# A change to a kernel

A Trainium2 kernel in Tile. Each change is traced through the code before it is run; then its result is given, and at the end why.

## The reference

~~~python
import numpy as np
import jax
import jax.numpy as jnp
def _softmax(x, axis=-1):
    return jax.nn.softmax(x, axis=axis)
def _gelu(x):
    return jax.nn.gelu(x, approximate=True)
def _silu(x):
    return jax.nn.silu(x)
def _sigmoid(x):
    return jax.nn.sigmoid(x)
def _layernorm(x, axis=-1, eps=1e-05):
    m = jnp.mean(x, axis=axis, keepdims=True)
    v = jnp.var(x, axis=axis, keepdims=True)
    return (x - m) / jnp.sqrt(v + eps)
def _scatter_add(tgt, idx, src, axis=0):
    return tgt.at[idx].add(src)
def _segment_sum(src, seg, n):
    return jax.ops.segment_sum(src, seg, n)
kernel_name = 'mk_sandwich_d1_jaxref_r8_c21502'
def setup_inputs(seed: int=0):
    np.random.seed(seed)
    _w = jnp.asarray
    def _L0_attn_setup():
        import jax, jax.numpy as jnp
        import numpy as np
        Q_DIM = 512
        N_HEADS = 32
        HEAD_DIM = 128
        INNER = N_HEADS * HEAD_DIM
        EPS = 1e-06
        def rms_norm(x, w):
            xf = x.astype(jnp.float32)
            var = jnp.mean(xf * xf, axis=-1, keepdims=True)
            return (w.astype(jnp.float32) * xf * jax.lax.rsqrt(var + EPS)).astype(x.dtype)
        key = jax.random.key(seed)
        ks = jax.random.split(key, 12)
        s = 1.0 / np.sqrt(Q_DIM)
        return {'hidden_states': jax.random.normal(ks[0], (2, 256, Q_DIM), dtype=jnp.float32), 'Wq': jax.random.normal(ks[1], (Q_DIM, INNER), dtype=jnp.float32) * s, 'bq': jnp.zeros((INNER,), dtype=jnp.float32), 'Wk': jax.random.normal(ks[2], (Q_DIM, INNER), dtype=jnp.float32) * s, 'bk': jnp.zeros((INNER,), dtype=jnp.float32), 'Wv': jax.random.normal(ks[3], (Q_DIM, INNER), dtype=jnp.float32) * s, 'bv': jnp.zeros((INNER,), dtype=jnp.float32), 'Wo': jax.random.normal(ks[4], (INNER, Q_DIM), dtype=jnp.float32) * s, 'bo': jnp.zeros((Q_DIM,), dtype=jnp.float32), 'gq': jnp.ones((INNER,), dtype=jnp.float32), 'gk': jnp.ones((INNER,), dtype=jnp.float32)}
    _L0_attn_in = _L0_attn_setup()
    def _L0_ffn_setup():
        import jax, jax.numpy as jnp
        import numpy as np
        MAX_THRESHOLD = 1.0 / 8.0
        SCALING = 32.0 / 16.0
        key = jax.random.key(seed)
        ks = jax.random.split(key, 8)
        B_, S, D, O, E, R = (4, 256, 512, 512, 8, 16)
        sd = 1.0 / np.sqrt(D)
        return {'x': jax.random.normal(ks[0], (B_, S, D), jnp.float32), 'W_base': jax.random.normal(ks[1], (O, D), jnp.float32) * sd, 'b_base': jax.random.normal(ks[2], (O,), jnp.float32) * 0.01, 'W_gate': jax.random.normal(ks[3], (E, D), jnp.float32) * sd, 'W_thr': jax.random.normal(ks[4], (1, D), jnp.float32) * sd, 'b_thr': jax.random.normal(ks[5], (1,), jnp.float32) * 0.01, 'A': jax.random.normal(ks[6], (E, R, D), jnp.float32) * sd, 'B': jax.random.normal(ks[7], (O,), jnp.float32)[None, :, None] * jnp.zeros((E, O, R), jnp.float32) + jax.random.normal(jax.random.fold_in(key, 7), (E, O, R), jnp.float32) * (1.0 / np.sqrt(R))}
    _L0_ffn_in = _L0_ffn_setup()
    _d = {'L0_attn_hidden_states': _L0_attn_in['hidden_states'], 'L0_attn_Wq': _L0_attn_in['Wq'], 'L0_attn_bq': _L0_attn_in['bq'], 'L0_attn_Wk': _L0_attn_in['Wk'], 'L0_attn_bk': _L0_attn_in['bk'], 'L0_attn_Wv': _L0_attn_in['Wv'], 'L0_attn_bv': _L0_attn_in['bv'], 'L0_attn_Wo': _L0_attn_in['Wo'], 'L0_attn_bo': _L0_attn_in['bo'], 'L0_attn_gq': _L0_attn_in['gq'], 'L0_attn_gk': _L0_attn_in['gk'], 'L0_ffn_W_base': _L0_ffn_in['W_base'], 'L0_ffn_b_base': _L0_ffn_in['b_base'], 'L0_ffn_W_gate': _L0_ffn_in['W_gate'], 'L0_ffn_W_thr': _L0_ffn_in['W_thr'], 'L0_ffn_b_thr': _L0_ffn_in['b_thr'], 'L0_ffn_A': _L0_ffn_in['A'], 'L0_ffn_B': _L0_ffn_in['B']}
    _x0 = _d['L0_attn_hidden_states']
    _d['L0_attn_hidden_states'] = jax.random.normal(jax.random.fold_in(jax.random.key(seed), 1), (2, 512, 512), dtype=_x0.dtype)
    del _x0
    return _d
def reference(L0_attn_hidden_states, L0_attn_Wq, L0_attn_bq, L0_attn_Wk, L0_attn_bk, L0_attn_Wv, L0_attn_bv, L0_attn_Wo, L0_attn_bo, L0_attn_gq, L0_attn_gk, L0_ffn_W_base, L0_ffn_b_base, L0_ffn_W_gate, L0_ffn_W_thr, L0_ffn_b_thr, L0_ffn_A, L0_ffn_B):
    def _L0_attn_ref(hidden_states, Wq, bq, Wk, bk, Wv, bv, Wo, bo, gq, gk):
        import jax, jax.numpy as jnp
        import numpy as np
        Q_DIM = 512
        N_HEADS = 32
        HEAD_DIM = 128
        INNER = N_HEADS * HEAD_DIM
        EPS = 1e-06
        def rms_norm(x, w):
            xf = x.astype(jnp.float32)
            var = jnp.mean(xf * xf, axis=-1, keepdims=True)
            return (w.astype(jnp.float32) * xf * jax.lax.rsqrt(var + EPS)).astype(x.dtype)
        B, S, _ = hidden_states.shape
        q = hidden_states @ Wq + bq
        k = hidden_states @ Wk + bk
        v = hidden_states @ Wv + bv
        q = rms_norm(q, gq)
        k = rms_norm(k, gk)
        q = q.reshape(B, S, N_HEADS, HEAD_DIM).transpose(0, 2, 1, 3)
        k = k.reshape(B, S, N_HEADS, HEAD_DIM).transpose(0, 2, 1, 3)
        v = v.reshape(B, S, N_HEADS, HEAD_DIM).transpose(0, 2, 1, 3)
        scale = 1.0 / np.sqrt(HEAD_DIM)
        attn = jnp.einsum('bhqd,bhkd->bhqk', q.astype(jnp.float32), k.astype(jnp.float32)) * scale
        attn = jax.nn.softmax(attn, axis=-1)
        out = jnp.einsum('bhqk,bhkd->bhqd', attn, v.astype(jnp.float32))
        out = out.transpose(0, 2, 1, 3).reshape(B, S, INNER).astype(hidden_states.dtype)
        return out @ Wo + bo
    def _L0_ffn_ref(x, W_base, b_base, W_gate, W_thr, b_thr, A, B):
        import jax, jax.numpy as jnp
        import numpy as np
        MAX_THRESHOLD = 1.0 / 8.0
        SCALING = 32.0 / 16.0
        base = jnp.einsum('bsd,od->bso', x, W_base) + b_base
        D = x.shape[-1]
        xf = x.reshape(-1, D)
        gate_logits = jax.nn.softmax(xf @ W_gate.T, axis=-1)
        thresholds = jax.nn.sigmoid(xf @ W_thr.T + b_thr) * MAX_THRESHOLD
        adapted = gate_logits - thresholds
        selected = (adapted >= 0).astype(x.dtype)
        weights = adapted * selected
        wsum = jnp.sum(weights, axis=-1, keepdims=True)
        wsum = jnp.where(wsum == 0, jnp.ones_like(wsum), wsum)
        weights = weights / wsum
        h = jnp.einsum('nd,erd->ner', xf, A)
        moe = jnp.einsum('ner,ne,eor->no', h, weights, B) * SCALING
        out = base + moe.reshape(base.shape)
        return out
    x = L0_attn_hidden_states
    x = x + _layernorm(_L0_attn_ref(_layernorm(x, axis=-1), L0_attn_Wq, L0_attn_bq, L0_attn_Wk, L0_attn_bk, L0_attn_Wv, L0_attn_bv, L0_attn_Wo, L0_attn_bo, L0_attn_gq, L0_attn_gk), axis=-1)
    x = x + _layernorm(_L0_ffn_ref(_layernorm(x, axis=-1), L0_ffn_W_base, L0_ffn_b_base, L0_ffn_W_gate, L0_ffn_W_thr, L0_ffn_b_thr, L0_ffn_A, L0_ffn_B), axis=-1)
    return x
_drawn_inputs = setup_inputs
def setup_inputs(seed=0):
    import zlib
    import numpy as np
    out = dict(_drawn_inputs(seed))
    spreads = {'L0_attn_bq': (0.0, 0.1),
     'L0_attn_bk': (0.0, 0.8),
     'L0_attn_bv': (0.0, 0.1),
     'L0_attn_bo': (0.0, 0.1),
     'L0_attn_gq': (1.0, 0.2),
     'L0_attn_gk': (1.0, 0.2)}
    factors = {'L0_ffn_b_base': 8.0}
    for name, (base, spread) in spreads.items():
        noise = np.random.default_rng([zlib.crc32(name.encode()), seed]).standard_normal(out[name].shape)
        drawn = base * np.exp(spread * noise) if base else spread * noise
        out[name] = jnp.asarray(drawn.astype(out[name].dtype))
    for name, factor in factors.items():
        out[name] = (out[name] * factor).astype(out[name].dtype)
    return out
~~~

## The kernel

This version passes the check below.

~~~python
from contextlib import ExitStack
import concourse.bass as bass
import concourse.tile as tile
from concourse import mybir
from concourse.bass import ts
from concourse.bass_isa import ReduceOp
from concourse._compat import with_exitstack
F32 = mybir.dt.float32
AF = mybir.ActivationFunctionType
ALU = mybir.AluOpType
AX = mybir.AxisListType
P = 128
S = 512
D = 512
H = 32
INNER = H * P
NT = S // P
NK = D // P
GH = 4
E, R = 8, 16
ET = mybir.EngineType
BANKS = (("ps", ("ps", "ps", "ps")), ("o", ("aux", "aux")), ("aux", ("ps", "aux", "aux")))
IN_ORDER = {ET.PE, ET.DVE, ET.Activation, ET.Pool}
LN_EPS = 1e-5
RMS_EPS = 1e-6
@with_exitstack
def kernel_body(ctx: ExitStack, tc: tile.TileContext, x, wq, wk, wv, wo, vecs, rows, wbase, gates, bexp, out):
    nc = tc.nc
    B = x.shape[0]
    N = H * B
    const = ctx.enter_context(tc.tile_pool(name="const", bufs=1))
    xpool = ctx.enter_context(tc.tile_pool(name="xpool", bufs=B * NT // 2))
    npool = ctx.enter_context(tc.tile_pool(name="npool", bufs=B * NK))
    ypool = ctx.enter_context(tc.tile_pool(name="ypool", bufs=6))
    upool = ctx.enter_context(tc.tile_pool(name="upool", bufs=7))
    vpool = ctx.enter_context(tc.tile_pool(name="vpool", bufs=4))
    qpool = ctx.enter_context(tc.tile_pool(name="qpool", bufs=5))
    kpool = ctx.enter_context(tc.tile_pool(name="kpool", bufs=5))
    opool = ctx.enter_context(tc.tile_pool(name="opool", bufs=16))
    spool = ctx.enter_context(tc.tile_pool(name="spool", bufs=3))
    tmp = ctx.enter_context(tc.tile_pool(name="tmp", bufs=4))
    wpool = ctx.enter_context(tc.tile_pool(name="wpool", bufs=2))
    hpool = ctx.enter_context(tc.tile_pool(name="hpool", bufs=3))
    gpool = ctx.enter_context(tc.tile_pool(name="gpool", bufs=2))
    small = ctx.enter_context(tc.tile_pool(name="small", bufs=4))
    psum = ctx.enter_context(tc.tile_pool(name="psum", bufs=4, space=bass.MemoryType.PSUM))
    dram = ctx.enter_context(tc.tile_pool(name="dram", bufs=1, space=bass.MemoryType.DRAM))
    def tt(name):
        return tmp.tile([P, 512], F32, tag="tmp", name=name)
    def wide(name):
        return spool.tile([P, NT, 512], F32, tag="wide", name=name)
    turn_of = [0]
    def pt(name, tag=None):
        if tag is None:
            tag = ("ps", "aux")[turn_of[0] % 2]
            turn_of[0] += 1
        return psum.tile([P, 512], F32, tag=tag, name=name)
    def load_x(b, name):
        halves = [xpool.tile([P, 2, D], F32, tag="x", name=f"{name}{b}_{u}") for u in range(NT // 2)]
        xts = [halves[t // 2][:, t % 2, :] for t in range(NT)]
        for t in range(NT):
            (nc.sync, nc.scalar)[b].dma_start(out=xts[t], in_=x[b, ts(t, P), :])
        return xts
    def load_w(src, name):
        w = wpool.tile([P, 4, 512], F32, tag="w", name=name)
        nc.sync.dma_start(out=w, in_=src.rearrange("(c p) f -> p c f", p=P))
        return w
    xs = [load_x(b, "x") for b in range(B)]
    wq0 = load_w(wq[:, ts(0, GH * P)], "w_q0")
    ones = const.tile([P, P], F32, tag="ones", name="ones")
    nc.vector.memset(ones, 1.0)
    epst = const.tile([P, 3], F32, tag="epst", name="epst")
    nc.gpsimd.memset(epst[:, 0:1], LN_EPS)
    nc.gpsimd.memset(epst[:, 1:2], RMS_EPS)
    nc.gpsimd.memset(epst[:, 2:3], P * RMS_EPS)
    root = const.tile([P, 1], F32, tag="root", name="root")
    nc.scalar.activation(root, epst[:, 0:1], AF.Sqrt)
    count = tt("count")
    nc.vector.tensor_tensor_scan(count[:, 0:32], ones[:, 0:32], ones[:, 0:32], 0.0, ALU.add, ALU.mult)
    nc.vector.transpose(count[:, 32:64], count[:, 0:32])
    same = const.tile([P, 4, 32], F32, tag="same", name="same")
    nc.vector.tensor_tensor(
        same,
        count[:, 0:32].unsqueeze(1).to_broadcast([P, 4, 32]),
        count[:, 32:64].unsqueeze(1).to_broadcast([P, 4, 32]),
        ALU.is_equal,
    )
    ident = const.tile([P, P], F32, tag="ident", name="ident")
    nc.vector.memset(ident, 0.0)
    for i in range(4):
        nc.vector.tensor_copy(ident[ts(i, 32), ts(i, 32)], same[ts(i, 32), i, :])
    vec = const.tile([P, 5, H], F32, tag="vec", name="vec")
    nc.sync.dma_start(out=vec, in_=vecs)
    bq, bk, bv = (vec[:, i, :] for i in range(3))
    row = const.tile([P, 2 * D + 1], F32, tag="row", name="row")
    bo_b, bbase_b, bthr = row[:, 0:D], row[:, D : 2 * D], row[:, 2 * D : 2 * D + 1]
    nbthr = const.tile([P, 1], F32, tag="nbthr", name="nbthr")
    def norms(srcs, name):
        waiting = []
        def ready():
            i, mv, rs = waiting.pop(0)
            nc.vector.reciprocal(rs, rs)
            shift = small.tile([P, 1], F32, tag="shift", name=f"shift_{name}_{i}")
            nc.vector.scalar_tensor_tensor(shift, mv[:, 0:1], -1.0, rs, ALU.mult, ALU.mult)
            return i, rs, shift
        for i, src in enumerate(srcs):
            st = small.tile([P, 6], F32, tag="st", name=f"st_{name}_{i}")
            mv = small.tile([P, 2], F32, tag="mv", name=f"mv_{name}_{i}")
            nc.vector.bn_stats(st, src)
            nc.vector.bn_aggr(mv, st)
            rs = small.tile([P, 1], F32, tag="rs", name=f"rs_{name}_{i}")
            nc.scalar.activation(rs, mv[:, 1:2], AF.Sqrt, bias=epst[:, 0:1], scale=1.0)
            waiting.append((i, mv, rs))
            if i > 0:
                yield ready()
        yield ready()
    def norm_transposed(tiles, name, tag):
        n = wide(f"n_{name}")
        pss = [pt(f"nt_{name}_{c}", tag) for c in range(NK)]
        for i, rs, shift in norms(tiles, name):
            nc.scalar.activation(n[:, i, :], tiles[i], AF.Identity, bias=shift, scale=rs)
            for c in range(NK):
                nc.tensor.transpose(pss[c][:, ts(i, P)], n[:, i, ts(c, P)], ident)
        def tiles_of():
            outs = []
            for c in range(NK):
                o = npool.tile([P, 512], F32, tag="nT", name=f"nT_{name}_{c}")
                if c % 2 == 0:
                    nc.vector.tensor_copy(o, pss[c])
                else:
                    nc.scalar.copy(o, pss[c])
                outs.append(o)
            return outs
        return tiles_of
    def token_sums(xTs):
        (b11, b21), (b12, b22) = ((xT[0:2], xT[2:4]) for xT in xTs)
        t1, t2, t3, t4 = (xpool.tile([P, 2, 512], F32, tag="x", name=f"t{i + 1}") for i in range(4))
        for c in range(2):
            nc.vector.tensor_tensor(t1[:, c], b12[c], b11[c], ALU.subtract)
            nc.vector.tensor_tensor(t2[:, c], b22[c], t1[:, c], ALU.subtract)
            nc.vector.tensor_tensor(t3[:, c], b22[c], b12[c], ALU.subtract)
            nc.vector.tensor_tensor(t4[:, c], b21[c], t2[:, c], ALU.subtract)
        return [[t[:, c] for c in range(2)] for t in (t1, t2, t3, t4)]
    def weight_sums(w, name):
        a11, a12, a21, a22 = w[:, 0:2, 0:256], w[:, 2:4, 0:256], w[:, 0:2, 256:512], w[:, 2:4, 256:512]
        pairs = [vpool.tile([P, 4, 256], F32, tag="v", name=f"s{i}_{name}") for i in range(2)]
        s1, s2, s3, s4 = out = [t[:, i : i + 2] for t in pairs for i in (0, 2)]
        nc.gpsimd.tensor_tensor(s1, a21, a22, ALU.add)
        nc.gpsimd.tensor_tensor(s2, s1, a11, ALU.subtract)
        nc.gpsimd.tensor_tensor(s3, a11, a21, ALU.subtract)
        nc.gpsimd.tensor_tensor(s4, a12, s2, ALU.subtract)
        return [a11, a12, a22] + out
    def project(xTs, sums, w_src, bias, step, name, pools, keep, accs, parts, between=lambda: None):
        G = H // GH
        begun = set()
        parts = {0: parts}
        opened = {}
        two = range(2)
        def load_next(g):
            if g < G:
                parts[g] = weight_sums(load_w(w_src[:, ts(g, GH * P)], f"w_{name}{g}"), f"{name}{g}")
        def product(g, i, a, x, j, tag=None):
            ps = pt(f"p{i}_{name}{g}_{j}", tag)
            for c in range(2):
                nc.tensor.matmul(ps, a[:, c, ts(j, P)], x[c], start=(c == 0), stop=(c == 1))
            return ps
        def column(v, g, j):
            return v[:, g * GH + j : g * GH + j + 1]
        def tile_of(what, g, j):
            return opool.tile([P, 512], F32, tag="o", name=f"{what}_{name}{g}_{j}")
        def head(g, b, j):
            pool, tag = pools[j // 2 if len(pools) > 1 else 0]
            return pool.tile([P, 512], F32, tag=tag, name=f"{name}{b}_{g * GH + j}")
        def keep_it(o, g, b, j):
            h = g * GH + j
            if b not in begun:
                begun.add(b)
                nc.scalar.activation(accs[b], o, AF.Square)
            else:
                sq = tt(f"sq_{name}{b}_{h}")
                nc.scalar.activation(sq, o, AF.Square)
                nc.gpsimd.tensor_tensor(accs[b], accs[b], sq, ALU.add)
            nc.sync.dma_start(out=keep[b, h], in_=o)
        def open_chunk(g, tag=None):
            a11, a12 = parts[g][0:2]
            ps1 = [product(g, 1, a11, xTs[0][0:2], j, tag) for j in two]
            ps2 = [product(g, 2, a12, xTs[0][2:4], j, tag) for j in two]
            u1 = opened[g] = [tile_of("u1", g, j) for j in two]
            def leave():
                for j in two:
                    nc.scalar.activation(u1[j], ps1[j], AF.Identity, bias=column(bias, g, j), scale=1.0)
                for j in two:
                    o = head(g, 0, j)
                    nc.vector.tensor_tensor(o, ps2[j], u1[j], ALU.add)
                    keep_it(o, g, 0, j)
            return leave
        if len(xTs) < B:
            load_next(1)
            leave = open_chunk(0, "ps")
            second = norm_transposed(xs[1], "a1", "aux")
            leave()
            xTs.append(second())
            leave = open_chunk(1, "ps")
            sums.extend(token_sums(xTs))
            leave()
        t1, t2, t3, t4 = sums
        for g in range(G):
            if g + 1 not in parts:
                load_next(g + 1)
            a11, a12, a22, s1, s2, s3, s4 = parts.pop(g)
            if g not in opened:
                parts[g] = (a11, a12)
                open_chunk(g)()
                del parts[g]
            u1 = opened.pop(g)
            between()
            u2 = [tile_of("u2", g, j) for j in two]
            for j in two:
                ps = product(g, 6, s2, t2, j)
                nc.vector.tensor_tensor(u2[j], ps, u1[j], ALU.add)
            between()
            u3 = [tile_of("u3", g, j) for j in two]
            for j in two:
                ps = product(g, 7, s3, t3, j)
                nc.vector.scalar_tensor_tensor(u3[j], ps, column(step, g, j), u2[j], ALU.add, ALU.add)
            between()
            for j in two:
                ps = product(g, 4, a22, t4, j)
                o = head(g, 0, j + 2)
                nc.vector.tensor_tensor(o, ps, u3[j], ALU.add)
                keep_it(o, g, 0, j + 2)
            between()
            for j in two:
                ps = product(g, 5, s1, t1, j)
                o = head(g, 1, j + 2)
                nc.vector.tensor_tensor(o, ps, u3[j], ALU.add)
                nc.vector.tensor_tensor(u2[j], ps, u2[j], ALU.add)
                keep_it(o, g, 1, j + 2)
            between()
            for j in two:
                ps = product(g, 3, s4, xTs[1][2:4], j)
                o = head(g, 1, j)
                nc.vector.tensor_tensor(o, ps, u2[j], ALU.add)
                keep_it(o, g, 1, j)
            yield g
    def attention():
        xTs = [norm_transposed(xs[0], "a0", "aux")()]
        gqk = const.tile([P, H], F32, tag="gqk", name="gqk")
        rqs = [ypool.tile([P, 512], F32, tag="y", name=f"rq{b}") for b in range(B)]
        rks = [const.tile([P, NT], F32, tag=f"rk{b}", name=f"rk{b}") for b in range(B)]
        keptq = dram.tile([B, H, P, 512], F32, tag="q", name="keptq")
        keptk = dram.tile([B, H, P, 512], F32, tag="k", name="keptk")
        G = GH * B
        NG = H // GH
        accq = [ypool.tile([P, 512], F32, tag="y", name=f"accq{b}") for b in range(B)]
        acck = [ypool.tile([P, 512], F32, tag="y", name=f"acck{b}") for b in range(B)]
        steps = const.tile([P, 2, H], F32, tag="steps", name="steps")
        keptw = dram.tile([NG // 2, 4, 2, P, 512], F32, tag="w", name="keptw")
        wvq = wv.rearrange("(k c p) (q f) -> k c p q f", p=P, c=2, f=512)
        def value_sums(p, c):
            a11, a12, a21, a22 = ws = [kpool.tile([P, 512], F32, tag="k", name=f"a{i}_v{p}_{c}") for i in range(4)]
            for w, (q, k) in zip(ws, ((0, 0), (0, 1), (1, 0), (1, 1))):
                nc.sync.dma_start(out=w, in_=wvq[k, c, :, 2 * p + q, :])
            s1, s3, s4 = a22, a21, a12
            s2 = kpool.tile([P, 512], F32, tag="k", name=f"s2_v{p}_{c}")
            nc.gpsimd.tensor_tensor(s1, a21, a22, ALU.add)
            nc.gpsimd.tensor_tensor(s2, s1, a11, ALU.subtract)
            nc.gpsimd.tensor_tensor(s3, a11, a21, ALU.subtract)
            nc.gpsimd.tensor_tensor(s4, a12, s2, ALU.subtract)
            for i, w in enumerate((s1, s2, s3, s4)):
                nc.sync.dma_start(out=keptw[p, i, c], in_=w)
        WG = NG - 2
        keptwo = dram.tile([WG, 2, P, 2, 512], F32, tag="wo", name="keptwo")
        woq = wo.rearrange("(g j k p) f -> g k p j f", j=2, k=2, p=P)
        wo_halves = {}
        def load_halves(g):
            pool, tag = ((hpool, "h"), (gpool, "g"))[g % 2]
            wo_halves[g] = [pool.tile([P, 2, 512], F32, tag=tag, name=f"wo{g}_{k}") for k in range(2)]
            for k in range(2):
                nc.sync.dma_start(out=wo_halves[g][k], in_=woq[g, k])
        def output_sums(g):
            of = wo_halves[g]
            (b11, b12), (b21, b22) = ([w[:, :, ts(e, 256)] for e in range(2)] for w in of)
            nc.vector.tensor_tensor(b11, b12, b11, ALU.subtract)
            nc.vector.tensor_tensor(b12, b22, b12, ALU.subtract)
            nc.vector.tensor_tensor(b22, b22, b11, ALU.subtract)
            nc.vector.tensor_tensor(b21, b22, b21, ALU.subtract)
            for k in range(2):
                nc.sync.dma_start(out=keptwo[g, k], in_=of[k])
        keptqs = dram.tile([B, H, P, 512], F32, tag="qs", name="keptqs")
        scale_steps = []
        def scale_some():
            for _ in range(2):
                if scale_steps:
                    scale_steps.pop(0)()
        def scalings():
            fours = {}
            def four_of(n):
                g, b = divmod(n, B)
                q4 = fours[n] = wide(f"q4_{b}_{g}")
                nc.sync.dma_start(out=q4, in_=keptq[b, ts(g, GH)].rearrange("h p f -> p h f"))
            def scaled(n, j):
                g, b = divmod(n, B)
                q, h = fours[n][:, j, :], g * GH + j
                nc.vector.scalar_tensor_tensor(q, q, gqk[:, h : h + 1], rqs[b], ALU.mult, ALU.mult)
                nc.sync.dma_start(out=keptqs[b, h], in_=q)
                if j == GH - 1 and n + 3 < NG * B:
                    four_of(n + 3)
            for n in range(3):
                four_of(n)
            return [lambda n=n, j=j: scaled(n, j) for n in range(NG * B) for j in range(GH)]
        for i in range(2):
            of, to = (v.rearrange("p (g j) -> p g j", j=GH) for v in (vec[:, i, :], steps[:, i, :]))
            nc.vector.tensor_tensor(to[:, :, 0:2], of[:, :, 2:4], of[:, :, 0:2], ALU.subtract)
        sums4 = []
        for g in project(xTs, sums4, wq, bq, steps[:, 0, :], "q", [(qpool, "q")], keptq, accq, weight_sums(wq0, "q0")):
            if g == 0:
                nc.sync.dma_start(out=row, in_=rows.partition_broadcast(P))
            if g == 2:
                nc.vector.tensor_scalar(nbthr, bthr, -1.0, None, ALU.mult)
                nc.vector.tensor_tensor(gqk, vec[:, 3, :], vec[:, 4, :], ALU.mult)
            if g == NG - 2:
                k_parts = weight_sums(load_w(wk[:, ts(0, GH * P)], "w_k0"), "k0")
            value_sums(g // 2, g % 2)
            if 0 < g <= WG:
                output_sums(g - 1)
            if g < WG:
                load_halves(g)
        for g in project(xTs, sums4, wk, bk, steps[:, 1, :], "k", [(kpool, "k"), (upool, "u")], keptk, acck, k_parts, between=scale_some):
            if g == 0:
                for b in range(B):
                    ssq = pt(f"ssq{b}")
                    nc.tensor.matmul(ssq, ones, accq[b], start=True, stop=True)
                    nc.scalar.activation(rqs[b], ssq, AF.Sqrt, bias=epst[:, 1:2], scale=1.0 / INNER)
                    nc.vector.reciprocal(rqs[b], rqs[b])
                scale_steps.extend(scalings())
        def key_scales(b):
            ssk = pt(f"ssk{b}")
            for t in range(NT):
                nc.tensor.matmul(ssk[:, t : t + 1], acck[b][:, ts(t, P)], ones[:, 0:1], start=True, stop=True)
            nc.scalar.activation(rks[b], ssk[:, 0:NT], AF.Sqrt, bias=epst[:, 2:3], scale=float(P) / INNER)
            nc.vector.reciprocal(rks[b], rks[b])
        vs, wos = {}, {}
        def load_wo(g):
            wos[g] = []
            for k in range(2):
                w = hpool.tile([P, 2, 512], F32, tag="h", name=f"wo{g}_{k}")
                nc.sync.dma_start(out=w, in_=wo[ts(2 * g + k, 2 * P), :].rearrange("(j p) f -> p j f", p=P))
                wos[g] += [w[:, j, :] for j in range(2)]
        keptv = dram.tile([B, H // GH, NT, P, 512], F32, tag="v", name="keptv")
        def values():
            t1, t2, t3, t4 = sums4
            (b11, b21), (_, b22) = ((xT[0:2], xT[2:4]) for xT in xTs)
            def weights(p, i):
                w = hpool.tile([P, 2, 512], F32, tag="h", name=f"w{i}_v{p}")
                if i in (1, 2, 4):
                    q, k = ((0, 0), (0, 1), None, (1, 1))[i - 1]
                    nc.sync.dma_start(out=w, in_=wvq[k, :, :, 2 * p + q, :].rearrange("c p f -> p c f"))
                else:
                    nc.sync.dma_start(out=w, in_=keptw[p, {5: 0, 6: 1, 7: 2, 3: 3}[i]].rearrange("c p f -> p c f"))
                return w
            order = ((1, b11), (2, b21), (6, t2), (7, t3), (4, t4), (5, t1), (3, b22))
            todo = [(p, tiles, i, x) for p in range(NG // 2) for tiles in ((0, 1), (2, 3)) for i, x in order]
            ws = [weights(p, i) for p, _, i, _ in todo[0:2]]
            u1, u2, u3 = {}, {}, {}
            for n, (p, tiles, i, x) in enumerate(todo):
                w = ws.pop(0)
                if n + 2 < len(todo):
                    ws.append(weights(todo[n + 2][0], todo[n + 2][2]))
                for t in tiles:
                    ps = bank("aux")
                    for c in range(2):
                        nc.tensor.matmul(ps, x[c][:, ts(t, P)], w[:, c, :], start=(c == 0), stop=(c == 1))
                    def tile_of(what):
                        return upool.tile([P, 512], F32, tag="u", name=f"{what}_v{p}_{t}")
                    def exits(i=i, p=p, t=t, ps=ps, tile_of=tile_of):
                        def keep(b, half, u):
                            o = tile_of(f"o{b}{half}")
                            nc.vector.tensor_tensor(o, ps, u, ALU.add)
                            nc.sync.dma_start(out=keptv[b, 2 * p + half, t], in_=o)
                        if i == 1:
                            u1[t] = tile_of("u1")
                            nc.scalar.copy(u1[t], ps)
                        elif i == 2:
                            keep(0, 0, u1[t])
                        elif i == 6:
                            u2[t] = u1[t]
                            nc.vector.tensor_tensor(u2[t], ps, u1[t], ALU.add)
                        elif i == 7:
                            u3[t] = tile_of("u3")
                            nc.vector.tensor_tensor(u3[t], ps, u2[t], ALU.add)
                        elif i == 4:
                            keep(0, 1, u3[t])
                        elif i == 5:
                            keep(1, 1, u3[t])
                            nc.vector.tensor_tensor(u2[t], ps, u2[t], ALU.add)
                        else:
                            keep(1, 0, u2[t])
                    yield exits
        def fetch_v(b, c):
            v = vpool.tile([P, NT, 256], F32, tag="v", name=f"v{b}_{c}")
            src = keptv[b, c // 2].rearrange("t p f -> p t f")
            nc.sync.dma_start(out=v, in_=src[:, :, ts(c % 2, 256)])
            vs[b, c] = v
        qs, kk = {}, {}
        def fetch(i):
            h, b = divmod(i, B)
            k = kpool.tile([P, 512], F32, tag="k", name=f"kh{b}_{h}")
            nc.sync.dma_start(out=k, in_=keptk[b, h])
            q = qpool.tile([P, 512], F32, tag="q", name=f"qh{b}_{h}")
            nc.sync.dma_start(out=q, in_=keptqs[b, h])
            qs[i], kk[i] = q, k
        ss, ms = {}, {}
        banks = {tag: [pt(f"{tag}_{n}", of) for n, of in enumerate(tags)] for tag, tags in BANKS}
        pending = []
        def bank(tag):
            tile = banks[tag].pop(0)
            banks[tag].append(tile)
            while any(of is tile for of, _ in pending):
                pending.pop(0)[1]()
            return tile
        def leaves(work):
            pending.append((banks["aux"][-1], work))
        def scores(i):
            h, b = divmod(i, B)
            s = wide(f"s{b}_{h}")
            for k in range(NT):
                ps = bank("ps")
                nc.tensor.matmul(ps, kk[i][:, ts(k, P)], qs[i], start=True, stop=True)
                nc.scalar.activation(s[:, k, :], ps, AF.Copy, scale=rks[b][:, k : k + 1])
            ss[i] = s
        def top_of(i):
            if i == N:
                return
            s = ss[i]
            m = spool.tile([P, 2, 512], F32, tag="m", name=f"m{i}", bufs=1)
            nc.vector.tensor_tensor(m, s[:, 0:2, :], s[:, 2:4, :], ALU.max)
            nc.vector.tensor_tensor(m[:, 0, :], m[:, 0, :], m[:, 1, :], ALU.max)
            ms[i] = tt(f"top{i}")
            nc.gpsimd.partition_all_reduce(ms[i], m[:, 0, :], P, ReduceOp.max)
        def sums(i, part):
            quarters = small.tile([P, NT, 16], F32, tag="quarters", name=f"quarters{i}")
            nc.vector.tensor_reduce(
                quarters.rearrange("p k j -> p (k j)"),
                ss[i].rearrange("p k (j r) -> p (k j) r", r=32),
                AX.X,
                ALU.add,
                apply_transpose=True,
            )
            nc.vector.tensor_reduce(part, quarters.rearrange("p k j -> p j k"), AX.X, ALU.add)
        def reciprocals(turns, part):
            n = len(turns)
            psd = bank("aux")[:, 0 : n * 16]
            nc.tensor.matmul(
                psd, same.rearrange("p i c -> p (i c)"), part.rearrange("p n j -> p (n j)"), start=True, stop=True
            )
            inv = small.tile([P, 2, 16], F32, tag="inv", name=f"inv{turns[0]}")[:, 0:n]
            nc.vector.reciprocal(inv.rearrange("p n j -> p (n j)"), psd)
            for k, i in enumerate(turns):
                r = tt(f"r{i}")
                nc.vector.transpose(
                    r.rearrange("p (j c) -> p j c", c=32), inv[:, k].unsqueeze(2).to_broadcast([P, 16, 32])
                )
                yield i, r
        def below_top(i):
            s, top = ss[i], ms[i]
            nc.vector.tensor_tensor(s, s, top.unsqueeze(1).to_broadcast([P, NT, 512]), ALU.subtract)
        def exponentials(i):
            nc.scalar.activation(ss[i], ss[i], AF.Exp)
        os, left_of = {}, {}
        def weighted(i):
            h, b = divmod(i, B)
            c, j = divmod(h, 2)
            po = bank("o")
            for k in range(NT):
                nc.tensor.matmul(po, vs[b, c][:, k, ts(j, P)], ss[i][:, k, :], start=(k == 0), stop=(k == NT - 1))
            pos[i] = po
        pos = {}
        def divided(i, r):
            h, b = divmod(i, B)
            po = pos.pop(i)
            o = opool.tile([P, 512], F32, tag="o", name=f"oh{b}_{h}")
            nc.vector.tensor_tensor(o, po, r, ALU.mult)
            nc.scalar.activation(o, o, AF.Identity, bias=bv[:, h : h + 1], scale=1.0)
            os[b, h] = o
            if (b, h % 2) != (1, 0):
                left_of[{(0, 0): 1, (0, 1): 2, (1, 1): 4}[b, h % 2], h // 2] = o
        two_halves = [wpool.tile([P, 4, 512], F32, tag="w", name=f"acc{n}") for n in range(2)]
        accs = [t[:, n, :] for t in two_halves for n in range(4)]
        accs += [ypool.tile([P, 512], F32, tag="y", name=f"acc_y{n}") for n in range(6)]
        accs = [a.rearrange("p (t e) -> p t e", t=2) for a in accs]
        acc = {i + 1: accs[2 * i : 2 * i + 2] for i in range(7)}
        right_of = {}
        def head_sums(c):
            def tile_of(i):
                return opool.tile([P, 512], F32, tag="o", name=f"s{i}_o{c}")
            a11, a12, a21, a22 = (os[b, 2 * c + k] for b in range(B) for k in range(2))
            s3 = tile_of(3)
            nc.vector.tensor_tensor(s3, a11, a21, ALU.subtract)
            nc.vector.tensor_tensor(a21, a21, a22, ALU.add)
            left_of.update({(5, c): a21, (7, c): s3})
            yield
            s2, s4 = tile_of(2), tile_of(4)
            nc.vector.tensor_tensor(s2, a21, a11, ALU.subtract)
            nc.vector.tensor_tensor(s4, a12, s2, ALU.subtract)
            left_of.update({(3, c): s4, (6, c): s2})
            yield
        product_order = (1, 2, 4, 5, 7, 6, 3)
        def load_right(g, n):
            w = gpool.tile([P, 2, 512], F32, tag="g", name=f"wr{g}_{n}")
            for half, i in enumerate(product_order[2 * n : 2 * n + 2]):
                k, e = {1: (0, 0), 2: (1, 0), 3: (1, 1), 4: (1, 0), 5: (0, 0), 6: (1, 1), 7: (0, 1)}[i]
                src = (woq if i <= 3 else keptwo)[g, k]
                nc.sync.dma_start(out=w[:, half, :].rearrange("p (j f) -> p j f", j=2), in_=src[:, :, ts(e, 256)])
                right_of[i, g] = w[:, half, :].rearrange("p (j f) -> p j f", j=2)
        def through_wo(g, i, u):
            ps = bank("aux").rearrange("p (t e) -> p t e", t=2)
            for t in range(2):
                for j in range(2):
                    a = left_of[i, 2 * g + j][:, ts(2 * u + t, P)]
                    nc.tensor.matmul(ps[:, t, :], a, right_of[i, g][:, j, :], start=(j == 0), stop=(j == 1))
            to = acc[i][u]
            def add():
                if g > 0:
                    new = upool.tile([P, 512], F32, tag="u", name=f"w{i}_{g}_{u}").rearrange("p (t e) -> p t e", t=2)
                    nc.scalar.copy(new, ps)
                    nc.gpsimd.dma_start(out=to, in_=new, accum_op=ALU.add)
                elif i in bias_of:
                    nc.vector.tensor_tensor(to, ps, bias_of[i].unsqueeze(1).to_broadcast([P, 2, 256]), ALU.add)
                else:
                    nc.scalar.copy(to, ps)
            return add
        bias_of = {1: bo_b[:, 0:256], 5: bo_b[:, 256:512]}
        nc.vector.tensor_tensor(bias_of[5], bias_of[5], bias_of[1], ALU.subtract)
        y_pairs = {}
        def combined(u):
            for b in range(B):
                y_pairs[b, u] = xpool.tile([P, 2, 512], F32, tag="x", name=f"y{b}_{u}")
            a1, a2, a3, a4, a5, a6, a7 = (acc[i + 1][u] for i in range(7))
            (c11, c12), (c21, c22) = ([y_pairs[b, u][:, :, ts(e, 256)] for e in range(2)] for b in range(B))
            for out, p, q, op in (
                (c11, a1, a2, ALU.add),
                (a6, a1, a6, ALU.add),
                (a7, a6, a7, ALU.add),
                (a6, a6, a5, ALU.add),
                (c12, a6, a3, ALU.add),
                (c21, a7, a4, ALU.subtract),
                (c22, a7, a5, ALU.add),
            ):
                yield lambda out=out, p=p, q=q, op=op: nc.vector.tensor_tensor(out, p, q, op)
        def y_tile(b, t):
            return y_pairs[b, t // 2][:, t % 2, :]
        def outward(g, b, t, tag=None):
            ps = pt(f"psy{b}_{g}_{t}", tag) if tag else bank("aux")
            for j in range(GH):
                o = os[b, g * GH + j]
                nc.tensor.matmul(ps, o[:, ts(t, P)], wos[g][j], start=(j == 0), stop=(j == GH - 1))
            return lambda: nc.vector.tensor_tensor(y_tile(b, t), ps, y_tile(b, t), ALU.add)
        wo_tasks = {i: [] for i in range(N + 1)}
        for g in range(WG):
            for k in range(14):
                wo_tasks[G * (g + 1) + k * G // 14].append(
                    lambda g=g, k=k: through_wo(g, product_order[k // 2], k % 2)
                )
        last = N - G
        for b, t, n in [(b, t, n) for n, (b, t) in enumerate((b, 2 * u + t) for u in range(2) for b in range(B) for t in range(2))]:
            wo_tasks[last + n + 1].append(lambda b=b, t=t: outward(WG, b, t))
        v_steps = values()
        for n in range(28):
            next(v_steps)()
            if n in (2, 4):
                key_scales(n // 2 - 1)
            if n == 12:
                for i in range(3):
                    fetch(i)
            if n == 18:
                scores(0)
                top_of(0)
        for c in range(2):
            for b in range(B):
                fetch_v(b, c)
        combining = []
        left = 28 * (NG // 2 - 1)
        for i in range(N):
            g, n = divmod(i, G)
            if i + 3 < N:
                fetch(i + 3)
            c, n4 = divmod(i, 2 * B)
            if 2 <= n4 and 0 < c < H // 2 - 1:
                fetch_v(n4 - 2, c + 1)
            if g >= WG and n == 6:
                load_wo(g)
            if g < WG and n == 7:
                for k in range(2):
                    load_right(g, k)
            if 0 < g <= WG and n in (2, 4):
                load_right(g - 1, 1 + n // 2)
            if n == 0 and g > WG:
                combining = [step for u in range(2) for step in combined(u)]
            if i % 2 == 1:
                part = small.tile([P, 2, 16], F32, tag="part", name=f"part{i}")
            if i > 0:
                sums(i - 1, part[:, (i - 1) % 2])
            below_top(i)
            if i + 1 < N:
                scores(i + 1)
            exponentials(i)
            if i > 0 and i % 2 == 0 or i == N - 1:
                turns = (i - 2, i - 1) if i % 2 == 0 else (i - 1,)
                for turn, r in reciprocals(turns, part[:, 0 : len(turns)]):
                    divided(turn, r)
            want = 28 * (i + 1) // G if i < G else 28 + 56 * (i + 1 - G) // (5 * G - 4)
            while left and 84 - left < want:
                leaves(next(v_steps))
                left -= 1
            for task in wo_tasks[i]:
                leaves(task())
            top_of(i + 1)
            if n4 == 1:
                of_pair = head_sums(c - 1)
            if n4 % 2 == 1 and 0 < c <= 2 * WG:
                next(of_pair)
            for _ in range(3):
                if combining:
                    combining.pop(0)()
            while len(pending) > (len(wo_tasks[i]) if i >= last else 0):
                pending.pop(0)[1]()
            weighted(i)
        for task in wo_tasks[N]:
            leaves(task())
        sums(N - 1, part[:, 1])
        while pending:
            pending.pop(0)[1]()
        for turn, r in reciprocals((N - 1,), part[:, 1:2]):
            divided(turn, r)
        again = [[kpool.tile([P, 512], F32, tag="k", name=f"xr{b}_{t}") for t in range(NT)] for b in range(B)]
        for b in range(B):
            for t in range(NT):
                nc.sync.dma_start(out=again[b][t], in_=x[b, ts(t, P), :])
        wb = load_w(wbase, "wb")
        bexp_sb = gpool.tile([P, 2, 512], F32, tag="g", name="bexp_sb")[:, 0, :]
        gate_sb = gpool.tile([P, 1024], F32, tag="g", name="gate_sb")[:, 0 : NK * (E * R + E + 1)].rearrange(
            "p (c f) -> p c f", c=NK
        )
        nc.sync.dma_start(out=gate_sb, in_=gates.rearrange("(c p) f -> p c f", p=P))
        nc.sync.dma_start(out=bexp_sb, in_=bexp)
        x2s = [[y_tile(b, t) for t in range(NT)] for b in range(B)]
        first, second = (Ffn(b, x2s[b], wb, gate_sb, bexp_sb) for b in range(B))
        adds = [[outward(NG - 1, b, t, ("ps", "aux")[b]) for t in range(NT)] for b in range(B)]
        for add in adds[0]:
            add()
        residual(again[0], x2s[0], "r0")
        first.norm()
        first.turn()
        first.gate_products()
        for add in adds[1]:
            add()
        residual(again[1], x2s[1], "r1")
        first.base(range(NT))
        second.norm()
        first.gates()
        second.turn()
        first.hidden()
        second.gate_products()
        first.experts(range(NT))
        first_z = list(first.z())
        second.gates()
        second.base(range(2))
        second.hidden()
        second.base(range(2, 3))
        second.experts(range(3))
        second.base(range(3, NT))
        second.experts(range(3, NT))
        first.finish(first_z)
        second.finish(second.z(), direct=(NT - 1,))
    def residual(xts, ys, name):
        waiting = []
        def add():
            i, rs = waiting.pop(0)
            nc.vector.scalar_tensor_tensor(ys[i], ys[i], rs, xts[i], ALU.mult, ALU.add)
        for i, rs, shift in norms(ys, name):
            nc.scalar.activation(xts[i], xts[i], AF.Identity, bias=shift, scale=1.0)
            if waiting:
                add()
            waiting.append((i, rs))
        add()
    class Ffn:
        def __init__(self, b, xs, w, gate_sb, bexp_sb):
            self.b, self.xs, self.w, self.gate_sb, self.bexp_sb = b, xs, w, gate_sb, bexp_sb
            self.pss = {}
        def norm(self):
            self.turned = norm_transposed(self.xs, f"f{self.b}", "ps")
        def turn(self):
            self.xT = self.turned()
        def gate_products(self):
            b, W = self.b, E * R + E + 1
            self.hs = wide(f"hs{b}")[:, :, 0:W]
            for u in range(NT // 2):
                ps = pt(f"hg{b}_{u}", "ps")[:, 0 : 2 * W].rearrange("p (t f) -> p t f", t=2)
                for t in range(2):
                    for c in range(NK):
                        x = self.xT[c][:, ts(2 * u + t, P)]
                        nc.tensor.matmul(ps[:, t, :], x, self.gate_sb[:, c, :], start=(c == 0), stop=(c == NK - 1))
                nc.scalar.copy(self.hs[:, ts(u, 2), :], ps)
        def base(self, tiles):
            for t in tiles:
                ps = self.pss[t] = pt(f"f{self.b}_{t}", "aux")
                for c in range(NK):
                    nc.tensor.matmul(ps, self.xT[c][:, ts(t, P)], self.w[:, c, :], start=(c == 0), stop=False)
        def gates(self):
            b, hs = self.b, self.hs
            def sm(name, n=NT):
                return small.tile([P, n], F32, tag=name, name=f"{name}{b}", bufs=1)
            def per_token(v):
                return v.unsqueeze(2).to_broadcast([P, NT, E])
            gl = hs[:, :, E * R : E * R + E]
            mx = sm("gmx")
            nc.vector.tensor_reduce(mx, gl, AX.X, ALU.max)
            ew = small.tile([P, NT, E], F32, tag="ew", name=f"ew{b}", bufs=1)
            nc.vector.tensor_tensor(ew, gl, per_token(mx), ALU.subtract)
            nc.scalar.activation(ew, ew, AF.Exp)
            thr = sm("thr")
            nc.scalar.activation(thr, hs[:, :, E * R + E], AF.Exp, bias=nbthr, scale=-1.0)
            nc.vector.tensor_scalar(thr, thr, 8.0, 8.0, ALU.mult, ALU.add)
            nc.vector.reciprocal(thr, thr)
            se = sm("gse")
            nc.vector.tensor_reduce(se, ew, AX.X, ALU.add)
            nc.vector.reciprocal(se, se)
            nc.vector.tensor_tensor(ew, ew, per_token(se), ALU.mult)
            nc.vector.tensor_tensor(ew, ew, per_token(thr), ALU.subtract)
            nc.vector.tensor_scalar(ew, ew, 0.0, None, ALU.max)
            ws = sm("gws")
            nc.vector.tensor_reduce(ws, ew, AX.X, ALU.add)
            iz = sm("giz")
            nc.vector.tensor_scalar(iz, ws, 0.0, None, ALU.is_equal)
            nc.vector.tensor_tensor(ws, ws, iz, ALU.add)
            nc.vector.reciprocal(ws, ws)
            nc.vector.tensor_scalar(ws, ws, 2.0, None, ALU.mult)
            nc.vector.tensor_tensor(ew, ew, per_token(ws), ALU.mult)
            self.hws = []
            for t in range(NT):
                hw = tt(f"hw{b}_{t}")
                nc.vector.tensor_tensor(
                    hw[:, 0 : E * R].rearrange("p (e r) -> p e r", r=R),
                    hs[:, t, 0 : E * R].rearrange("p (e r) -> p e r", r=R),
                    ew[:, t, :].unsqueeze(2).to_broadcast([P, E, R]),
                    ALU.mult,
                )
                self.hws.append(hw)
        def hidden(self):
            pst = pt(f"hT{self.b}", "ps")
            for t in range(NT):
                nc.tensor.transpose(pst[:, ts(t, P)], self.hws[t][:, 0:P], ident)
            self.hT = opool.tile([P, 512], F32, tag="o", name=f"hwT{self.b}")
            nc.scalar.copy(self.hT, pst)
        def experts(self, tiles):
            for t in tiles:
                nc.tensor.matmul(self.pss[t], self.hT[:, ts(t, P)], self.bexp_sb, start=False, stop=True)
        def z(self):
            for t in range(NT):
                z = opool.tile([P, 512], F32, tag="o", name=f"z{self.b}_{t}")
                nc.vector.tensor_tensor(z, self.pss[t], bbase_b, ALU.add)
                yield z
        def finish(self, zs, direct=()):
            got = []
            def coming():
                for z in zs:
                    got.append(z)
                    yield z
            for t, rs, shift in norms(coming(), f"z{self.b}"):
                z, x2 = got[t], self.xs[t]
                if t in direct:
                    nc.scalar.activation(x2, x2, AF.Identity, bias=shift, scale=1.0)
                    nc.vector.scalar_tensor_tensor(z, z, rs, x2, ALU.mult, ALU.add)
                else:
                    nc.scalar.activation(z, z, AF.Identity, bias=shift, scale=rs)
                    nc.gpsimd.tensor_tensor(z, z, x2, ALU.add)
                nc.sync.dma_start(out=out[self.b, ts(t, P), :], in_=z)
    with tc.manual_schedule(engines=IN_ORDER):
        attention()
def kernel(
    L0_attn_hidden_states, L0_attn_Wq, L0_attn_bq, L0_attn_Wk, L0_attn_bk, L0_attn_Wv, L0_attn_bv, L0_attn_Wo,
    L0_attn_bo, L0_attn_gq, L0_attn_gk, L0_ffn_W_base, L0_ffn_b_base, L0_ffn_W_gate, L0_ffn_W_thr, L0_ffn_b_thr,
    L0_ffn_A, L0_ffn_B,
):
    import numpy as np
    import concourse.bacc as bacc
    from concourse.bass_utils import run_bass_kernel_spmd
    head_vectors = [L0_attn_bq, L0_attn_bk, L0_attn_bv, L0_attn_gq, L0_attn_gk]
    arrays = {
        "x": L0_attn_hidden_states,
        "wq": L0_attn_Wq,
        "wk": L0_attn_Wk,
        "wv": L0_attn_Wv,
        "wo": L0_attn_Wo,
        "vecs": np.stack([np.asarray(v).reshape(H, P).T for v in head_vectors], axis=1),
        "rows": np.concatenate([np.asarray(v).reshape(-1) for v in (L0_attn_bo, L0_ffn_b_base, L0_ffn_b_thr)]),
        "wbase": np.asarray(L0_ffn_W_base).T,
        "gates": np.concatenate(
            [np.asarray(L0_ffn_A).reshape(E * R, D), np.asarray(L0_ffn_W_gate), np.asarray(L0_ffn_W_thr)], axis=0
        ).T,
        "bexp": np.asarray(L0_ffn_B).transpose(0, 2, 1).reshape(E * R, D),
    }
    arrays = {f"in_{k}": np.ascontiguousarray(v) for k, v in arrays.items()}
    shape = arrays["in_x"].shape
    nc = bacc.Bacc("TRN2", target_bir_lowering=False, num_devices=1)
    args = [nc.dram_tensor(k, v.shape, mybir.dt.from_np(v.dtype), kind="ExternalInput").ap() for k, v in arrays.items()]
    args.append(nc.dram_tensor("out", shape, F32, kind="ExternalOutput").ap())
    with tile.TileContext(nc) as tc:
        kernel_body(tc, *args)
    r = run_bass_kernel_spmd(nc, [arrays], core_ids=[0])
    return r.results[0]["out"]
~~~

## The check

Each version is built for the chip and then run in the instruction-level simulator with its race detector on. The run must end, and the outputs must be finite and agree with the reference within bounds. A version can fail by a data race, a semaphore race, a deadlock, NaN or inf, wrong values, a read of memory that it has not written, or a refusal by the build. The simulator fills memory that was never written with NaN and refuses most reads of bytes that still belong to an earlier tile. Tile gives a tile its slot at its first write; tiles of one tag take their slots in the order in which the code first writes them, while other ready work may be reordered; a deadlock over slots is found when the kernel is built.

## Change 1, to the kernel above

~~~diff
--- before.py
+++ after.py
@@ -332,7 +332,10 @@
                     ssq = pt(f"ssq{b}")
                     nc.tensor.matmul(ssq, ones, accq[b], start=True, stop=True)
                     nc.scalar.activation(rqs[b], ssq, AF.Sqrt, bias=epst[:, 1:2], scale=1.0 / INNER)
-                    nc.vector.reciprocal(rqs[b], rqs[b])
+                for t in range(NT):
+                    for b in range(B):
+                        of = rqs[b][:, ts(t, P)]
+                        scale_steps.append(lambda of=of: nc.vector.reciprocal(of, of))
                 scale_steps.extend(scalings())
         def key_scales(b):
             ssk = pt(f"ssk{b}")
~~~

### Trace

1. Inventory. The single hunk, in the body of the k `project` loop at `g == 0`, removes `nc.vector.reciprocal(rqs[b], rqs[b])` from inside the `b` loop. It adds, over t in 0..3 and b in 0..1, a closure appended to `scale_steps` that takes the reciprocal of `rqs[b][:, ts(t, P)]`, a [128,128] slice of a "y" tile. `scale_steps.extend(scalings())` then appends the existing steps behind these. No pool, tag, PSUM bank or semaphore is named anew.

2. Is each closure bound to its own slice? `lambda of=of:` fixes the slice at definition. `ts(t, P)` for t = 0..3 gives columns 0:128, 128:256, 256:384 and 384:512, which cover the 512 columns once each per b. The operand is fp32 in SBUF, in place with identical input and output patterns. That is legal for VectorE, so nothing is wrong here.

3. Does any reader of `rqs` run before its reciprocal? The writer is the `Sqrt` activation, issued at once. The reciprocals stand at list positions 0..7. The only readers are the `scaled` steps, at position 8 and beyond, through `nc.vector.scalar_tensor_tensor(q, q, gqk[...], rqs[b], ...)`. `scale_steps.pop(0)()` keeps list order, so all eight reciprocals are traced earlier on VectorE. Tile tracks both the ACT-to-DVE edge and the DVE-to-DVE edge on the tile. The order closes.

4. Does the moved work disturb slots of "wide"? `scalings()` still executes `four_of(n)` for n = 0..2 when it is called, filling three slots of the bufs=3 tag "wide". `four_of(n + 3)` is called after the last use of tile n, at j == 3. The delay of eight steps only shifts these later; their order is unchanged. No wait cycle appears.

5. How many steps does the list hold now? `scalings()` returns one lambda per n in range(NG * B) and j in range(GH). With NG = 32 // 4 = 8, B = 2 and GH = 4, that is 16 * 4 = 64. The hunk adds NT * B = 8. The total is 72.

6. How many pops are made? `scale_some` pops up to two. In `project`, each g calls `between()` after `u1 = opened.pop(g)`, after product 6, after product 7, after product 4 and after product 5: five calls. At g = 0 all five run before the first `yield g`, while `scale_steps` is still empty. The list is filled in the body at that yield. Then g = 1 makes 10 pops: the eight reciprocals, then scaled(0,0) and scaled(0,1). By the end of g = 4, 40 pops are done, the last being scaled step 31, (7,3). By the end of g = 7, 7 * 10 = 70 pops are done. The old list of 64 fitted into 70; the new list of 72 does not. Two remain.

7. Which two, and does anything drain them? Position 69, the last popped, is scaled step 61: n = 15, j = 1. Left over are (15,2) and (15,3). `divmod(15, 2)` gives g = 7, b = 1, so h = 30 and h = 31. After the loop, `key_scales`, `values` and the attention loop never touch `scale_steps`; its only uses are the definition, `scale_some` and the `extend`. The q projection passes no `between` and runs earlier anyway. So `nc.sync.dma_start(out=keptqs[b, h], in_=q)` is never traced for keptqs[1, 30] and keptqs[1, 31].

8. Are those blocks read? `fetch(i)` for every i up to 63 executes `nc.sync.dma_start(out=q, in_=keptqs[b, h])`. i = 61 gives h = 30, b = 1, and i = 63 gives h = 31, b = 1. At i = 58 in the main loop, `fetch(i + 3)` is `fetch(61)`, which loads 128 x 512 fp32 from a DRAM tile region that no instruction has written. No write of that region exists for a dependency to wait on, so timing cannot repair it. The simulator holds NaN in those bytes; the scores matmul of i = 61 would carry them on into softmax and the output if the load were let through.

9. Other places. q tile n = 15 has been loaded by `four_of(15)`, called from step (12,3), and two of its four rows are simply unused. Its slot is released after its last traced access, so later "wide" tiles are not blocked. No build rule is broken by the smaller reciprocals.

10. Weighing. One fault was found, and it occurs on every schedule: 72 steps against 70 pops leave keptqs[1,30] and keptqs[1,31] unwritten before `fetch` reads them. The first event is the read of never-written DRAM; NaN spreading through head 30 of batch 1 is its consequence. The forecast is a failure by reading unwritten memory, with a NaN report as the nearest alternative label.

Verdict before the run: it reads memory that it has not written, or goes out of bounds (chance of passing: 3 in 100).

### Result

The version produced NaN or inf.

~~~text
NonfiniteError: keptqs_227 has 65536 nan elements, 100%
~~~

## Trying a fix

Steps 5 to 8 found it: 72 list entries against 70 pops leave `keptqs[1, 30]` and `keptqs[1, 31]` unwritten. The 65536 NaN elements of `keptqs_227` match one 128 x 512 block. A drain after the k loop keeps all eight slices separate.

~~~diff
--- before.py
+++ after.py
@@ -338,4 +338,6 @@
                         scale_steps.append(lambda of=of: nc.vector.reciprocal(of, of))
                 scale_steps.extend(scalings())
+        while scale_steps:
+            scale_some()
         def key_scales(b):
             ssk = pt(f"ssk{b}")
~~~

The drain makes one more `scale_some()` call, which traces (15,2) and (15,3), so all 64 blocks are stored before the first `fetch`. These two steps call no `four_of`, since 15 + 3 is not below 16, and their "wide" tile comes before `s0_0`. The "y" slots of `rqs` are released before the `acc_y` tiles are first written. The remaining risk is a second fault in the sliced reciprocals, whose order and coverage appear complete. Chance of passing: 95 in 100.

The patched version passed the check.

The pass confirms that the two leftover closures were the fault; the patched version was not run on a chip. The patch cures it: one extra `scale_some()` emits both missing stores, and all eight reciprocal slices stay. It gives up the place of the last two scalings between products, since they now follow the k loop. Another place to mend is the appended list, where half-width slices would give 68 closures.

## Why change 1 failed

Every queued closure must be popped before the first reader of what it writes. The rule comes from the code: Tile orders only instructions that were emitted, and a closure left in `scale_steps` emits none. Before the change the 64 closures of `scalings()` fitted in the 70 pops, with six to spare. A chip would be harmed too: two heads of batch 1 would take whatever that DRAM held as queries, and no wait could mend it.

The trace in hindsight. The forecast of a failure and its cause were right, but the verdict's label, a read of memory not written, was not the one reported: the result was NaN, which step 10 gave as the nearest alternative. Steps 5 to 8 decided it and hold, save one phrase of step 7: "its only uses are the definition, `scale_some` and the `extend`". The new `scale_steps.append` is a use as well, though it drains nothing. The message names `keptqs`, the source of the load, so the NaN was reported there and not at the scores matmul that step 8 followed; it does not say whether the load was carried out. Steps 2 to 4, on slices, order and slots, are supported by the patched version, which passes with the same closures in the same order. No second fault showed.

To carry over. When work is added to a list that is drained a fixed number of items per call, count the items against the calls made after the list is filled and before the first reader of the results; where the items are more than those calls take, each item left over must still be popped before the first reader of what it writes, for instance by a final drain.
